# A change to a kernel

A Trainium2 kernel in raw Bass. Each change is traced through the code before it is run; then its result is given, and at the end why.

## The kernel

This version passes the check below. Parts that the changes do not touch are left out, as marked.

~~~python
from contextlib import ExitStack
import math
import concourse.bass as bass
from concourse import mybir
F32 = mybir.dt.float32
F16 = mybir.dt.float16
BF16 = mybir.dt.bfloat16
ALU = mybir.AluOpType
ACT = mybir.ActivationFunctionType
AX = mybir.AxisListType
RMAX = bass.bass_isa.ReduceOp.max
P = 128
BANK = 512
HEADS = 16
HD = 16
D = HEADS * HD
EXPERTS, RANK = 8, 8
ER = EXPERTS * RANK
ROUND = 1.5 * 2.0 ** 23
# ... lines 20 to 23 left out
ROWS = 6 * HD
MROWS = 3
HI, MID, LO, INT = range(4)
E_KEYS = ((0, INT), (HD, INT), (2 * HD + 6, INT))
E_QUERIES = ((0, HI), (HD, MID), (2 * HD + 6, LO))
M_KEYS = ((64, HI), (64 + HD, MID), (64 + 2 * HD, LO))
M_QUERIES = ((64, INT), (64 + HD, INT), (64 + 2 * HD, INT))
M_AT, IROWS = 2 * HD, 6
E_ROWS = 3 * HD + IROWS
M_ROWS = slice(64, 64 + 3 * HD)
class Shapes:
    def __init__(self, x_shape, ctx_shape):
        self.B, self.LQ, _ = x_shape
# ... lines 37 to 39 left out
        self.NK = self.B * self.LK
        self.QC = 1024
        self.QT = self.QC // P
        self.NC = self.T // self.QC
        self.KT = 126
# ... lines 45 to 49 left out
        self.WHOLE = self.NK // BANK
# ... lines 51 to 58 left out
def along(ap, axis, n):
    shape = list(ap.shape)
    return ap.unsqueeze(axis).broadcast_to(shape[:axis] + [n] + shape[axis:])
def on_all_rows(vector):
    return vector.rearrange("(a n) -> a n", a=1).broadcast_to([P, vector.shape[0]])
class Kernel:
    def __init__(self, nc, sh, w, out):
        self.nc, self.sh, self.w, self.out = nc, sh, w, out
        self.count = {}
    def link(self, eng, ins, sem):
        self.count[id(sem)] = self.count.get(id(sem), 0) + 1
        ins.then_inc(sem, 1)
        eng.wait_ge(sem, self.count[id(sem)])
    def sb(self, ctx, name, shape, dt=F32):
        return ctx.enter_context(self.nc.sbuf_tensor(name, shape, dt))
    def sem(self, ctx, name):
        return self.sems.enter_context(self.nc.semaphore(name))
    def build(self):
        nc, sh = self.nc, self.sh
        with ExitStack() as self.sems, ExitStack() as ctx:
            self.PS = ctx.enter_context(nc.psum_tensor("PS", [P, 8, BANK], F32))
            self.x = self.sb(ctx, "x", [P, sh.NT, D])
            self.idf = self.sb(ctx, "idf", [P, P])
            self.idb = self.sb(ctx, "idb", [P, P], BF16)
            self.onesf = self.sb(ctx, "onesf", [P, P])
            self.gates = self.sb(ctx, "gates", [P, 4])
            self.dv = self.sem(ctx, "dve_chain")
# ... lines 86 to 121 left out
        nc, sh, w = self.nc, self.sh, self.w
# ... lines 123 to 147 left out
    def layernorm(self, ctx, tag, xn, extra_loads=None, keep=None):
        nc, sh = self.nc, self.sh
# ... lines 150 to 180 left out
    def transpose_rows(self, tag, src, dst, dt, halves=2):
        nc, sh = self.nc, self.sh
# ... lines 183 to 186 left out
        with ExitStack() as ctx:
# ... lines 188 to 194 left out
            def _(pe):
                for b in range(banks):
                    if b >= 8:
                        pe.wait_ge(taken, before + b - 7)
                    for i in range(per):
                        c, t = jobs[per * b + i]
                        last = pe.transpose(bank(b)[:, i * P:(i + 1) * P], src[:, t, c * P:(c + 1) * P], ident[:, :])
# ... lines 202 to 209 left out
    def split3(self, v, src, hi, mid, lo, tmp):
        self.link(v, v.tensor_copy(hi, src), self.dv)
        self.link(v, v.tensor_tensor(tmp, src, hi, ALU.subtract), self.dv)
        self.link(v, v.tensor_copy(mid, tmp), self.dv)
        self.link(v, v.tensor_tensor(lo, tmp, mid, ALU.subtract), self.dv)
    def to_tokens(self, tag, srcT, W, rows=D):
        nc, sh = self.nc, self.sh
        done = None
        with nc.Block() as block:
            @block.tensor
            def _(pe):
                for t in range(sh.NT):
                    for c in range(2):
                        ins = pe.matmul(self.PS[:, t // 2, (t % 2) * D:(t % 2 + 1) * D],
# ... lines 224 to 228 left out
    def first_queries(self):
        nc, sh, w = self.nc, self.sh, self.w
        NT = sh.NT
        G = NT * HEADS
        with ExitStack() as ctx:
            xn = self.sb(ctx, "xn0", [P, NT, D])
            xT = self.sb(ctx, "xT0", [P, 2, sh.T])
            W = self.sb(ctx, "wq0", [P, 2, D])
            bq = self.sb(ctx, "bq0", [P, D])
            tmp = self.sb(ctx, "q0_tmp", [P, NT, D])
            parts = self.sb(ctx, "q0_parts", [P, 4, NT, D], BF16)
# ... lines 240 to 250 left out
            with nc.Block() as block:
                @block.vector
                def _(v):
# ... lines 254 to 257 left out
                    tg = tmp[:, :, :].rearrange("p t (h d) -> p (t h) d", d=HD)
                    self.link(v, v.tensor_reduce(st[:, 0, :], qg, AX.X, ALU.max, apply_absolute_value=True), self.dv)
                    self.link(v, v.tensor_scalar(st[:, 0, :], st[:, 0, :], 0.25 / 127.0, 1e-8, ALU.mult, ALU.max), self.dv)
                    self.link(v, v.reciprocal(st[:, 1, :], st[:, 0, :]), self.dv)
                    self.link(v, v.tensor_scalar(st[:, 1, :], st[:, 1, :], 0.25, None, ALU.mult), self.dv)
                    self.link(v, v.tensor_tensor(tg, qg, along(st[:, 1, :], 2, HD), ALU.mult), self.dv)
                    ig = parts[:, INT].rearrange("p t (h d) -> p (t h) d", d=HD)
                    self.link(v, v.tensor_scalar(ig, tg, ROUND, ROUND, ALU.add, ALU.subtract), self.dv)
                    self.link(v, v.tensor_tensor(qg, ig, along(st[:, 0, :], 2, HD), ALU.mult), self.dv)
                    self.link(v, v.tensor_copy(sqs[:, :, :], st[:, 0, :].rearrange("p (t h) -> p h t", h=HEADS)), self.dv)
                    self.split3(v, q, parts[:, HI], parts[:, MID], parts[:, LO], tmp[:, :, :])
            stored = self.sem(ctx, "q0_stored")
            for i in range(4):
                self.transpose_rows(f"_q0{i}", parts[:, i], pT[:, i], BF16)
            with nc.Block() as block:
                @block.sync
                def _(sp):
                    sp.dma_start(self.d_sq[:, 0:HEADS, :], sqs[:, :, :]).then_inc(stored, 16)
                    for i in range(4):
                        for c in range(2):
                            sp.dma_start(self.d_q0[i, 8 * c:8 * c + 8].rearrange("h d n -> (h d) n"),
                                         pT[:, i, c, :]).then_inc(stored, 16)
                    sp.wait_ge(stored, 16 * 9)
# ... lines 281 to 295 stand in the diff
            sk = self.sb(ctx, "k_scales", [P, HEADS, NKT])
# ... lines 297 to 318 stand in the diff
                sp.dma_start(W[:, :, :], w["L0_xattn_Wkv"].rearrange("(c p) n -> p c n", p=P)).then_inc(ld_w, 16)
                sp.dma_start(bkv[:, :], on_all_rows(w["L0_xattn_bkv"])).then_inc(ld_w, 16)
                def load(g):
                    n = keys(g)
# ... lines 323 to 356 stand in the diff
                    if g >= 1:
                        pe.wait_ge(kT_ready, g)
# ... lines 359 to 392 stand in the diff
                    links += 1
                    ins.then_inc(ip_chain, 1)
                    g.wait_ge(ip_chain, links)
                for i in range(NG):
                    b = i % 2
# ... lines 398 to 406 stand in the diff
                        chained(g.tensor_copy(d[:, :, :, 4:6], along(d[:, :, :, 3], 3, 2)))
                        chained(g.tensor_copy(d[:, :, :, 1], t))
                        chained(g.tensor_tensor(d[:, :, :, 0], t, d[:, :, :, 1], ALU.subtract))
                        chained(g.tensor_copy(d[:, :, :, 2], d[:, :, :, 1]))
# ... lines 411 to 470 stand in the diff
            ones = self.sb(ctx, "v_ones", [P, 2], F16)
            cs = self.sb(ctx, "v_cs", [P, 4, HEADS * VQ])
# ... lines 473 to 481 stand in the diff
            sums = self.PS[:, 0, 0:HEADS * VQ]
            flat = vq[:, :, :, :].rearrange("p h t d -> p h (t d)")
            rows = HB * VQ
# ... lines 485 to 509 stand in the diff
                    pick = lambda a: a.rearrange("p (h q) -> p h q", q=VQ)[0:n, :, g]
                    L(v.tensor_scalar(pick(cs[:, 0, :]), pick(sums), -1.0, None, ALU.mult))
                L(v.tensor_scalar(cs[:, 1, :], cs[:, 0, :], 1.0 / 16.0, None, ALU.mult))
                L(v.tensor_scalar(cs[:, 1, :], cs[:, 1, :], ROUND, ROUND, ALU.add, ALU.subtract))
                L(v.tensor_scalar(cs[:, 2, :], cs[:, 1, :], 16.0, None, ALU.mult))
                L(v.tensor_copy(hl[:, 0, :], cs[:, 2, :]))
                L(v.tensor_tensor(hl[:, 1, :], cs[:, 0, :], cs[:, 2, :], ALU.subtract))
                v.sem_inc(sums_taken, 1)
                v.wait_ge(turned, 1)
                L(v.tensor_copy(hlT[0:rows, :, :, :].rearrange("p x b n -> p (x b n)"), self.PS[0:rows, 1, :].bitcast(F16)))
                v.sem_inc(ready, 1)
            @block.gpsimd
# ... lines 522 to 534 stand in the diff
                            ins = pe.matmul(self.PS[0:n, 0, col:col + 1], flat[0:KT, h, q * P:q * P + n], ones[0:KT, 0:1],
                                            start=True, stop=True)
                    ins.then_inc(summed, 1)
                pe.wait_ge(sums_taken, 1)
                for x in range(2):
                    for b in range(HB):
                        ins = pe.transpose(self.PS[0:rows, 1, :].bitcast(F16)[:, (x * HB + b) * P:(x * HB + b + 1) * P],
                                           hl[:, x, b * rows:(b + 1) * rows], ident[:, :])
                ins.then_inc(turned, 1)
            @block.sync
            def _(sp):
                W = NKT * 2 * HD
# ... lines 547 to 557 stand in the diff
                        b, r = (h // HB, (h % HB) * VQ) if h < HEADS else (0, 0)
                        sp.dma_start(self.d_v0[h, KT + x, :].rearrange("(q n) -> q n", n=P),
                                     hlT[r:r + VQ, x, b, :]).then_inc(stored, 16)
                sp.wait_ge(stored, 16 * (17 + 2 * (HEADS + 1)))
                sp.wait_ge(sv_stored, 16)
    def first_attention(self):
        nc, sh = self.nc, self.sh
        NE, NM, NC, KT, QC, QT, PIECES = sh.NE, sh.NM, sh.NC, sh.KT, sh.QC, sh.QT, sh.PIECES
        IB = 2 * NC
# ... lines 567 to 572 left out
        QW = QC // 4
# ... lines 574 to 577 left out
        with ExitStack() as ctx:
            Kb = self.sb(ctx, "a_K", [M_ROWS.stop, 2, sh.NK], BF16)
# ... lines 580 to 583 left out
            e = self.sb(ctx, "a_e", [KT, RE, QC])
            p = self.sb(ctx, "a_p", [P, RE, QC], F16)
            sel = self.sb(ctx, "a_sel", [P, 2 * HD])
            mx = self.sb(ctx, "a_mx", [P, QT * (sh.WHOLE + 1)])
            ms = self.sb(ctx, "a_ms", [P, 4, QT])
            mparts = self.sb(ctx, "a_mparts", [P, QT, P], BF16)
            og = self.sb(ctx, "a_og", [P, 2, QW])
            init = self.sem(ctx, "a_init")
# ... lines 592 to 597 stand in the diff
            av_done, scores_m, max_done = (self.sem(ctx, n) for n in ("av_done", "scores_m", "max_done"))
            m_ready, m_split, m_turned, m_rows = (self.sem(ctx, n) for n in ("m_ready", "m_split", "m_turned", "m_rows"))
            gathered, o_stored = self.sem(ctx, "o_gathered"), [self.sem(ctx, f"o_stored{i}") for i in range(2)]
# ... lines 601 to 608 left out
            O_BANK, M_BANK = 4, 5
            def key_rows(t):
                return sh.KLAST if t == sh.KTILES - 1 else KT
            stream = [("m", 1, j) for j in range(AHEAD, NM)] + [("m", 2, j) for j in range(AHEAD)]
            order, owed = [], []
            at = 0
            for slot in range(2 * NE):
                s, y = divmod(slot, 2)
                order.append(("e", s, y))
                if (s, y) == (TURN, 1):
                    order.append(("turn",))
# ... lines 620 to 631 left out
            def _(g):
# ... lines 633 to 662 left out
                def body(it, i):
                    for s in range(NE):
                        kk = i * NE + s
                        rows = key_rows(s)
                        held(exp_done, it * (IB * NE) + kk + 1)
                        g.tensor_scalar(p[0:rows, kk % RE, :], e[0:rows, kk % RE, :], 1.0, SHIFT,
                                        ALU.mult, ALU.add).then_inc(rounded, 1)
# ... lines 670 to 678 left out
            def load_scales(sp, h, b):
                sp.dma_start(skb[:, b, :], self.d_sk[:, h, :]).then_inc(ld_k[b], 16)
                sp.dma_start(sqb[:, b, :], self.d_sq[:, h, :]).then_inc(ld_k[b], 16)
            def load_k(sp, h, b, at):
                row, part = (M_KEYS + E_KEYS)[at]
                sp.dma_start(Kb[row:row + HD, b, :], self.d_k0[part, h]).then_inc(ld_k[b], 16)
            def load_inv(sp, h, b):
                sp.dma_start(Kb[M_AT:M_AT + IROWS, b, :], self.d_inv[h]).then_inc(ld_k[b], 16)
            def load_v(sp, h, b, at):
                r = slice(at * P // V_DMAS, (at + 1) * P // V_DMAS)
                sp.dma_start(Vb[r, b, :, :].rearrange("p t d -> p (t d)"), self.d_v0[h, r, 0:sh.KTILES * 2 * HD]).then_inc(ld_v[b], 16)
            def load_q(sp, h, c, b):
                for row, part in E_QUERIES + M_QUERIES:
                    sp.dma_start(Qb[row:row + HD, b, :], self.d_q0[part, h, :, c * QC:(c + 1) * QC]).then_inc(ld_q[b], 16)
            def store_o(sp, h, c, i):
                b = i % 2
                for j in range(4):
                    at = c * QC + j * QW
                    sp.dma_start(self.d_o[0][0].rearrange("(h d) t -> h d t", d=HD)[h, :, at:at + QW],
                                 og[32 * j:32 * j + HD, b, :]).then_inc(o_stored[b], 16)
                    sp.dma_start(self.d_s[0][0].rearrange("h (a t) -> h a t", a=1)[h, :, at:at + QW],
                                 og[32 * j + HD:32 * j + HD + 1, b, :]).then_inc(o_stored[b], 16)
# ... lines 701 to 711 stand in the diff
                    sp.dma_start(self.d_k0[part, HEADS], self.d_k0[part, 0]).then_inc(spare, 16)
                    sp.dma_start(self.d_q0[part, HEADS], self.d_q0[part, 0]).then_inc(spare, 16)
                sp.dma_start(self.d_inv[HEADS], self.d_inv[0]).then_inc(spare, 16)
                sp.dma_start(self.d_sk[:, HEADS, :], self.d_sk[:, 0, :]).then_inc(spare, 16)
                sp.dma_start(self.d_sq[:, HEADS, :], self.d_sq[:, 0, :]).then_inc(spare, 16)
                def body(g, i, first):
                    n = g * IB + i
                    if not first:
                        sp.wait_ge(scores_e, (n - 1) * NE)
                        sp.sem_inc(sp_held, 1)
                    hh, cc = divmod(i + 2, NC)
                    load_q(sp, 2 * g + hh, cc, (i + 2) % 4)
                    h, b = 2 * g + 1 + i // NC, 1 - i // NC
                    if i % NC == 0:
                        if not first:
                            sp.wait_ge(exp_done, n * NE)
                            sp.sem_inc(sp_held, 1)
                        load_scales(sp, h, b)
                        load_k(sp, h, b, 0)
                    if not first:
                        sp.wait_ge(gathered, n)
                        sp.sem_inc(sp_held, 1)
                        hp, cp = divmod(i - 1, NC)
                        store_o(sp, 2 * g + hp, cp, (i - 1) % IB)
                    if i % NC == 0:
                        for at in range(1, 6):
                            sp.wait_ge(exp_done, n * NE + 8 * at)
                            sp.sem_inc(sp_held, 1)
                            load_k(sp, h, b, at)
                        sp.wait_ge(exp_done, n * NE + 48)
                        sp.sem_inc(sp_held, 1)
                        load_inv(sp, h, b)
                        for at in range(V_DMAS):
                            sp.wait_ge(exp_done, n * NE + 56 + 8 * at)
                            sp.sem_inc(sp_held, 1)
                            if at == 0 and not first:
                                sp.wait_ge(av_done, n * NE)
                                sp.sem_inc(sp_held, 1)
# ... lines 750 to 762 left out
                for b in range(2):
                    sp.wait_ge(ld_k[b], 16 * K_DMAS * (LOOPS + (b == 0)))
                    sp.wait_ge(ld_v[b], 16 * V_DMAS * (LOOPS + (b == 0)))
            @block.tensor
            def _(pe):
                def e_half(g, i, s, y, first_body):
# ... lines 769 to 776 left out
                    last = pe.matmul(self.PS[0:key_rows(s), e_bank(i, s) + y, :], Kb[0:E_ROWS, (i // NC) % 2, s * KT:s * KT + key_rows(s)],
                                     Qb[0:E_ROWS, i % 4, y * BANK:(y + 1) * BANK], start=True, stop=True)
                    if y == 1:
                        last.then_inc(scores_e, 1)
                def m_piece(g, i, ahead, j, first=False):
# ... lines 782 to 789 stand in the diff
                        last = pe.matmul(self.PS[:, M_BANK + j % sh.SLOTS, c0:c0 + wd], Qb[M_ROWS, ii % 4, t * P:(t + 1) * P],
                                         Kb[M_ROWS, (ii // NC) % 2, k0:k0 + wd], start=True, stop=True)
                    last.then_inc(scores_m, 1)
                def m_turn(g, i, bank):
# ... lines 794 to 796 left out
                    for t in range(QT):
                        last = pe.transpose(self.PS[:, bank, :].bitcast(BF16)[:, t * P:(t + 1) * P],
                                            mparts[:, t, :], self.idb[:, :])
                    last.then_inc(m_turned, 1)
                def av(g, i, t, first_ever):
                    n, kk = g * IB + i, i * NE + t
                    pe.wait_ge(rounded, g * (IB * NE) + kk + 1)
                    if t == 0:
                        if not first_ever:
                            pe.wait_ge(gathered, n)
                        if i % NC == 0:
                            pe.wait_ge(ld_v[i // NC], 16 * V_DMAS * (g + 1))
                    for j in range(4):
                        pe.matmul(self.PS[32 * j:32 * j + 32, O_BANK, 0:QW], Vb[:, i // NC, t, :],
                                  p[:, kk % RE, j * QW:(j + 1) * QW], start=(t == 0), stop=False,
                                  tile_position=(0, 32 * j), skip_group_check=True)
                    for j in range(4):
                        last = pe.matmul(self.PS[32 * j:32 * j + 32, O_BANK, 0:QW], sel[0:key_rows(t), :],
                                         e[0:key_rows(t), kk % RE, j * QW:(j + 1) * QW], start=False,
                                         stop=(t == NE - 1), tile_position=(0, 32 * j), skip_group_check=True)
                    last.then_inc(av_done, 1)
# ... lines 818 to 845 left out
            def _(a):
# ... lines 847 to 851 left out
                def rows(n, b, bank):
# ... lines 853 to 920 left out
    def project(self, layer):
        nc, sh, w = self.nc, self.sh, self.w
        NT = sh.NT
        with ExitStack() as ctx:
# ... lines 925 to 927 left out
            W = self.sb(ctx, f"wp{layer}", [P, 2, D])
            bp = self.sb(ctx, f"bp{layer}", [P, D])
# ... lines 930 to 996 left out
        self.link(v, v.tensor_reduce(scale, src, AX.X, ALU.max, apply_absolute_value=True), self.dv)
# ... lines 998 to 1002 left out
    def turn_weight(self, tag, src, dst):
        nc = self.nc
        with ExitStack() as ctx:
# ... lines 1006 to 1008 left out
            def _(pe):
                for c in range(2):
                    for t in range(2):
                        last = pe.transpose(self.PS[:, 0, (2 * c + t) * P:(2 * c + t + 1) * P], src[:, t, c * P:(c + 1) * P], self.idf[:, :])
# ... lines 1013 to 1017 left out
    def transpose_back(self, srcT, dst):
        nc, sh = self.nc, self.sh
        with ExitStack() as ctx:
# ... lines 1021 to 1023 left out
            def _(pe):
                for t in range(sh.NT):
                    for c in range(2):
                        last = pe.transpose(self.PS[:, t // 2, (t % 2) * D + c * P:(t % 2) * D + (c + 1) * P],
# ... lines 1028 to 1033 left out
    def moe(self):
        nc, sh, w = self.nc, self.sh, self.w
# ... lines 1036 to 1038 left out
        with ExitStack() as ctx:
# ... lines 1040 to 1078 left out
            with ExitStack() as c2:
# ... lines 1080 to 1085 left out
                def _(pe):
# ... lines 1087 to 1089 left out
                    for t in range(NT):
                        for c in range(2):
                            ins = pe.matmul(psu[:, t, :], xT[:, c, t * P:(t + 1) * P], A1[:, c, :], start=(c == 0), stop=(c == 1))
# ... lines 1093 to 1216 left out
        nc, sh, w = self.nc, self.sh, self.w
# ... lines 1218 to 1264 left out
        nc, sh, w = self.nc, self.sh, self.w
# ... lines 1266 to 1294 left out
                def store(b):
                    sp.wait_ge(k_parts, b + 1)
                    sp.wait_ge(v_made, b + 1)
                    for bb in ([b, NB] if b == 0 else [b]):
                        for i in range(3):
                            for c in range(2):
                                sp.dma_start(self.d_k1[i, bb, 8 * c:8 * c + 8].rearrange("h d n -> (h d) n"),
                                             kp[:, i, c, :]).then_inc(kv_stored, 16)
                        sp.dma_start(self.d_v1[bb], vv[:, :, :, :].rearrange("p t h d -> p (t h d)")).then_inc(kv_stored, 16)
                    sp.wait_ge(kv_stored, 16 * 7 * (b + 2))
# ... lines 1305 to 1367 left out
    def second_attention(self):
        nc, sh = self.nc, self.sh
        LK, KT1, LQ = sh.LK, sh.KT1, sh.LQ
        NB = sh.B
        QH = 4
        NE = KT1
        SETS = 4
# ... lines 1375 to 1379 left out
        SLOTS = 3
        AHEAD = 12
        TURN = NE - 2
        QT = LQ // P
        NT = QH * QT
        WHOLE = LK // BANK
# ... lines 1386 to 1395 left out
        NM = len(pieces)
        assert NM % SLOTS == 0 and SLOTS * LEFT <= BANK
        stream = [(1, j) for j in range(AHEAD, NM)] + [(2, j) for j in range(AHEAD)]
        order, owed, at = [], [], 0
# ... lines 1400 to 1413 left out
        with ExitStack() as ctx:
# ... lines 1415 to 1433 left out
            O_BANK, M_BANK = 4, 5
# ... lines 1435 to 1675 left out
        nc, sh, w = self.nc, self.sh, self.w
# ... lines 1677 to 1763 left out
                    def rest(t):
                        pe.wait_ge(h_ready, t + 1)
                        if t >= 1:
                            pe.wait_ge(hT_ready, t)
                        for f in range(NF):
                            ins = pe.transpose(self.PS[:, 4, :].bitcast(BF16)[:, f * P:(f + 1) * P], hb[:, t % 2, f * P:(f + 1) * P], self.idb[:, :])
                        ins.then_inc(h_turned, 1)
                        pe.wait_ge(hT_ready, t + 1)
                        if t >= 2:
                            pe.wait_ge(o_taken, t - 1)
                        for f in range(NF):
                            ins = pe.matmul(self.PS[:, 5 + t % 2, 0:D], hT[:, t % 2, f * P:(f + 1) * P], to[:, f, :],
                                            start=(f == 0), stop=(f == NF - 1))
                        ins.then_inc(o_ps, 1)
# ... lines 1778 to 1876 left out
~~~

## The check

Each version is built for the chip and then run in the instruction-level simulator with its race detector on. The run must end, and the outputs must be finite and agree with the reference within bounds. A version can fail by a data race, a semaphore race, a deadlock, NaN or inf, wrong values, a read of memory that it has not written, or a refusal by the build. The simulator fills memory that was never written with NaN and refuses most reads of bytes that still belong to an earlier tile.

## Change 1, to the kernel above

~~~diff
--- before.py
+++ after.py
@@ -281,15 +281,22 @@
     def first_keys(self):
         nc, sh, w = self.nc, self.sh, self.w
         KT, NKT = sh.KT, sh.KTILES
+        GT = 2
+        NG = NKT // GT
+        GW = GT * KT
         self.vctx = ExitStack()
         self.v_raw = self.sb(self.vctx, "v_raw", [P, NKT, D])
-        GT = 2
-        NG = NKT // GT
+        self.v_top = self.sb(self.vctx, "v_top", [P, GT, D])
         with ExitStack() as ctx:
             W = self.sb(ctx, "wkv", [P, 2, 2 * D])
             bkv = self.sb(ctx, "bkv", [P, 2 * D])
+            bt = self.sb(ctx, "bkv_rest", [P, 2, 2 * D])
+            bp = self.sb(ctx, "bkv_parts", [P, 2 * D], BF16)
+            bm = self.sb(ctx, "bkv_mid", [P, 2 * D], BF16)
+            pick = self.sb(ctx, "bkv_rows", [P, P], BF16)
             RC = 6
-            cT = self.sb(ctx, "cT", [P, RC, 2, GT * KT])
+            self.ctx_loads = [(NG - i + RC - 1) // RC for i in range(RC)]
+            cT = self.sb(ctx, "cT", [P, RC, 2, GW])
             kf = self.sb(ctx, "kf", [P, 2, GT, D])
             tmp = self.sb(ctx, "k_tmp", [P, 2, GT, D])
             tmp2 = self.sb(ctx, "k_tmp2", [P, 2, GT, D])
@@ -297,22 +304,28 @@
             rk = self.sb(ctx, "k_recip", [P, 2, GT, HEADS])
             rk_tmp = self.sb(ctx, "k_recip_tmp", [P, GT, HEADS])
             ip = self.sb(ctx, "k_recip_parts", [P, 2, GT, HEADS, IROWS], BF16)
-            iT = self.sb(ctx, "k_recip_T", [HEADS * IROWS, 2, GT * KT], BF16)
+            iT = self.sb(ctx, "k_recip_T", [HEADS * IROWS, 2, GW], BF16)
+            v_abs = self.sb(ctx, "v_abs", [P, 2, GT, D])
             parts = self.sb(ctx, "k_parts", [P, 2, 4, GT, D], BF16)
-            kT = self.sb(ctx, "k_T", [P, 2, 4, 2, GT * KT], BF16)
-            ld_w, ld_c = self.sem(ctx, "wkv_loaded"), [self.sem(ctx, f"ctx_loaded{i}") for i in range(RC)]
-            kv_ready, kv_taken = self.sem(ctx, "kv_ready"), self.sem(ctx, "kv_taken")
+            kT = self.sb(ctx, "k_T", [P, 2, 4, 2, GW], BF16)
+            ld_w = self.sem(ctx, "wkv_loaded")
+            ld_c = self.part_loaded = [self.sem(ctx, f"part_loaded{i}") for i in range(RC)]
+            bias_ready = self.sem(ctx, "bkv_split")
+            kv_ready, kv_seen, v_taken = self.sem(ctx, "kv_ready"), self.sem(ctx, "kv_seen"), self.sem(ctx, "v0_taken")
+            to_cast, cast = self.sem(ctx, "k_to_cast"), self.sem(ctx, "k_cast")
             parts_ready, parts_T = self.sem(ctx, "parts_ready"), self.sem(ctx, "parts_transposed")
             kT_ready = self.sem(ctx, "kT_ready")
             rk_ready, ip_ready, ip_chain = (self.sem(ctx, n) for n in ("rk_ready", "ip_ready", "ip_chain"))
-            sk_stored = self.sem(ctx, "sk_stored")
             stored = [self.sem(ctx, f"k_stored{i}") for i in range(2)]
             zeroed = self.sem(ctx, "k_zeroed")
             block = ctx.enter_context(nc.Block())
             def keys(g):
-                return min(GT * KT, sh.NK - g * GT * KT)
+                return min(GW, sh.NK - g * GW)
             def tiles(g):
                 return [(j, min(KT, sh.NK - (g * GT + j) * KT)) for j in range(GT)]
+            def spans(g):
+                tl = tiles(g)
+                return [(slice(0, GT), KT)] if all(n == KT for _, n in tl) else [(slice(j, j + 1), n) for j, n in tl]
             NDMA_OUT = 8 + 1
             @block.sync
             def _(sp):
@@ -323,34 +336,35 @@
                     if g >= RC:
                         sp.wait_ge(kv_ready, g - RC + 1)
                     sp.dma_start(cT[:, g % RC, :, 0:n],
-                                 w["ctxT"][:, g * GT * KT:g * GT * KT + n].rearrange("(c p) n -> p c n", p=P)
+                                 w["ctxT"][:, g * GW:g * GW + n].rearrange("(c p) n -> p c n", p=P)
                                  ).then_inc(ld_c[g % RC], 16)
                 def store(g):
                     n = keys(g)
                     sp.wait_ge(kT_ready, g + 1)
                     for i in range(4):
                         for c in range(2):
-                            sp.dma_start(self.d_k0[i, 8 * c:8 * c + 8, :, g * GT * KT:g * GT * KT + n].rearrange("h d n -> (h d) n"),
+                            sp.dma_start(self.d_k0[i, 8 * c:8 * c + 8, :, g * GW:g * GW + n].rearrange("h d n -> (h d) n"),
                                          kT[:, g % 2, i, c, 0:n]).then_inc(stored[g % 2], 16)
-                    sp.dma_start(self.d_inv[0:HEADS, :, g * GT * KT:g * GT * KT + n].rearrange("h d n -> (h d) n"),
+                    sp.dma_start(self.d_inv[0:HEADS, :, g * GW:g * GW + n].rearrange("h d n -> (h d) n"),
                                  iT[:, g % 2, 0:n]).then_inc(stored[g % 2], 16)
                 for g in range(RC - 1):
                     load(g)
                 for g in range(NG):
                     if g + RC - 1 < NG:
                         load(g + RC - 1)
-                    if g >= 1:
-                        store(g - 1)
+                    if g >= 2:
+                        store(g - 2)
+                store(NG - 2)
                 store(NG - 1)
                 sp.wait_ge(parts_ready, NG)
-                sp.dma_start(self.d_sk[:, 0:HEADS, :], sk[:, :, :]).then_inc(sk_stored, 16)
+                sp.dma_start(self.d_sk[:, 0:HEADS, :], sk[:, :, :]).then_inc(stored[0], 16)
                 for i in range(2):
-                    sp.wait_ge(stored[i], 16 * NDMA_OUT * ((NG + 1 - i) // 2))
-                sp.wait_ge(sk_stored, 16)
+                    sp.wait_ge(stored[i], 16 * (NDMA_OUT * ((NG + 1 - i) // 2) + (i == 0)))
             @block.tensor
             def _(pe):
                 pe.wait_ge(ld_w, 32)
-                pe.wait_ge(zeroed, 5)
+                pe.wait_ge(zeroed, 11)
+                pe.wait_ge(bias_ready, 3)
                 def turn(g):
                     pe.wait_ge(parts_ready, g + 1)
                     pe.wait_ge(ip_ready, g + 1)
@@ -359,34 +373,47 @@
                     for i in range(4):
                         for c in range(2):
                             for j, n in tiles(g):
-                                pe.transpose(self.PS[:, 4 + i, :].bitcast(BF16)[:, c * GT * KT + j * KT:c * GT * KT + j * KT + KT],
+                                at = ((i % 2) * 2 + c) * GW + j * KT
+                                pe.transpose(self.PS[:, 4 + i // 2, :].bitcast(BF16)[:, at:at + KT],
                                              parts[0:KT, g % 2, i, j, c * P:(c + 1) * P], self.idb[0:KT, 0:KT])
                     for j, n in tiles(g):
-                        last = pe.transpose(self.PS[0:HEADS * IROWS, 4, :].bitcast(BF16)[:, (2 * GT + j) * KT:(2 * GT + j + 1) * KT],
+                        last = pe.transpose(self.PS[0:HEADS * IROWS, 6, :].bitcast(BF16)[:, j * KT:(j + 1) * KT],
                                             ip[0:KT, g % 2, j, :, :].rearrange("p h r -> p (h r)"), self.idb[0:KT, 0:KT])
                     last.then_inc(parts_T, 1)
                 for g in range(NG):
                     pe.wait_ge(ld_c[g % RC], 16 * (g // RC + 1))
                     if g >= 2:
-                        pe.wait_ge(kv_taken, g - 1)
-                    for j, n in tiles(g):
-                        for c in range(2):
-                            last = pe.matmul(self.PS[0:n, 2 * (g % 2) + j, :], cT[:, g % RC, c, j * KT:j * KT + n],
-                                             W[:, c, :], start=(c == 0), stop=(c == 1))
+                        pe.wait_ge(kv_seen, g - 1)
+                        pe.wait_ge(v_taken, g - 1)
+                    for y in range(2):
+                        for j, n in tiles(g):
+                            kv = self.PS[0:n, 2 * (g % 2) + y, j * D:(j + 1) * D]
+                            for c in range(2):
+                                pe.matmul(kv, cT[:, g % RC, c, j * KT:j * KT + n], W[:, c, y * D:(y + 1) * D],
+                                          start=(c == 0), stop=False)
+                            last = pe.matmul(kv, pick[0:96, 0:n], bp[0:96, y * D:(y + 1) * D], start=False, stop=True)
                     last.then_inc(kv_ready, 1)
-                    if g >= 1:
-                        turn(g - 1)
+                    if g >= 2:
+                        turn(g - 2)
+                turn(NG - 2)
                 turn(NG - 1)
             @block.gpsimd
             def _(g):
+                g.memset(pick[:, :], 0.0).then_inc(zeroed, 1)
+                g.wait_ge(zeroed, 1)
+                for i in range(3):
+                    g.memset(pick[32 * i:32 * i + 1, :], 1.0).then_inc(zeroed, 1)
+                    g.wait_ge(zeroed, 2 + i)
                 g.memset(self.v_raw[:, NKT - 1, :], 0.0).then_inc(zeroed, 1)
-                g.wait_ge(zeroed, 1)
+                g.memset(self.v_top[:, :, :], 0.0).then_inc(zeroed, 1)
+                g.wait_ge(zeroed, 6)
                 g.memset(self.v_raw[96:P, :, :], 0.0).then_inc(zeroed, 1)
-                g.wait_ge(zeroed, 2)
+                g.wait_ge(zeroed, 7)
                 g.memset(parts[:, :, :, :, :], 0.0).then_inc(zeroed, 1)
                 g.memset(ip[:, :, :, :, :], 0.0).then_inc(zeroed, 1)
                 g.memset(sk[:, :, :], 1.0).then_inc(zeroed, 1)
-                g.wait_ge(zeroed, 5)
+                g.memset(kf[:, :, :, :], 0.0).then_inc(zeroed, 1)
+                g.wait_ge(zeroed, 11)
                 links = 0
                 def chained(ins):
                     nonlocal links
@@ -398,9 +425,7 @@
                     g.wait_ge(rk_ready, i + 1)
                     if i >= 2:
                         g.wait_ge(parts_T, i - 1)
-                    whole = all(n == KT for _, n in tiles(i))
-                    for s, n in [(slice(0, GT), KT)] if whole else [(slice(j, j + 1), n) for j, n in tiles(i)]:
-                        nt = s.stop - s.start
+                    for s, n in spans(i):
                         r, t, d = rk[0:n, b, s, :], rk_tmp[0:n, s, :], ip[0:n, b, s, :, :]
                         chained(g.tensor_copy(d[:, :, :, 3], r))
                         chained(g.tensor_tensor(t, r, d[:, :, :, 3], ALU.subtract))
@@ -411,60 +436,123 @@
                     g.sem_inc(ip_ready, 1)
             @block.vector
             def _(v):
-                v.wait_ge(zeroed, 5)
+                by_head = lambda ap: ap.rearrange("p t (h d) -> p t h d", d=HD)
+                v.wait_ge(zeroed, 11)
                 v.wait_ge(ld_w, 32)
-                for g in range(NG):
+                self.link(v, v.tensor_copy(bp[:, :], bkv[:, :]), self.dv)
+                self.link(v, v.tensor_tensor(bt[:, 0, :], bkv[:, :], bp[:, :], ALU.subtract), self.dv)
+                self.link(v, v.tensor_copy(bm[:, :], bt[:, 0, :]), self.dv)
+                self.link(v, v.tensor_tensor(bt[:, 1, :], bt[:, 0, :], bm[:, :], ALU.subtract), self.dv)
+                v.tensor_copy(bp[32:64, :], bm[32:64, :]).then_inc(bias_ready, 1)
+                v.tensor_copy(bp[64:96, :], bt[64:96, 1, :]).then_inc(bias_ready, 1)
+                v.wait_ge(bias_ready, 2)
+                v.sem_inc(bias_ready, 1)
+                def scales(g):
                     b = g % 2
                     v.wait_ge(kv_ready, g + 1)
-                    tl = tiles(g)
-                    rows = [(slice(0, GT), KT)] if all(n == KT for _, n in tl) else [(slice(j, j + 1), n) for j, n in tl]
-                    for s, n in rows:
-                        ps = self.PS[0:n, 2 * b + s.start:2 * b + s.stop, :]
-                        nt = s.stop - s.start
-                        self.link(v, v.tensor_tensor(kf[0:n, b, s, :], ps[:, :, 0:D],
-                                                     along(bkv[0:n, 0:D], 1, nt), ALU.add), self.dv)
-                        self.link(v, v.tensor_tensor(self.v_raw[0:n, g * GT + s.start:g * GT + s.stop, :], ps[:, :, D:2 * D],
-                                                     along(bkv[0:n, D:2 * D], 1, nt), ALU.add), self.dv)
-                    v.sem_inc(kv_taken, 1)
+                    if g >= 2:
+                        v.wait_ge(ip_ready, g - 1)
+                    for s, n in spans(g):
+                        ps = self.PS[0:n, 2 * b, :].rearrange("p (t d) -> p t d", d=D)[:, s, :]
+                        sc = sk[0:n, :, g * GT + s.start:g * GT + s.stop].rearrange("p h t -> p t h")
+                        rc = rk[0:n, b, s, :]
+                        self.link(v, v.tensor_reduce(sc, by_head(ps), AX.X, ALU.max, apply_absolute_value=True), self.dv)
+                        self.link(v, v.tensor_scalar(sc, sc, 1.0 / 127.0, 1e-8, ALU.mult, ALU.max), self.dv)
+                        self.link(v, v.reciprocal(rc, sc), self.dv)
+                        if s.stop == GT:
+                            v.sem_inc(rk_ready, 1)
+                        self.link(v, v.tensor_tensor(by_head(tmp[0:n, b, s, :]), by_head(ps), along(rc, 3, HD), ALU.mult), self.dv)
+                    v.sem_inc(kv_seen, 1)
+                def rest(g):
+                    b = g % 2
+                    v.wait_ge(cast, 2 * g + 1)
+                    for s, n in spans(g):
+                        self.link(v, v.tensor_tensor(tmp2[0:n, b, s, :], kf[0:n, b, s, :], parts[0:n, b, HI, s, :], ALU.subtract), self.dv)
+                    v.sem_inc(to_cast, 1)
+                def largest(g):
+                    v.wait_ge(v_taken, g + 1)
+                    for s, n in spans(g):
+                        top = self.v_top[0:n, s, :]
+                        self.link(v, v.tensor_tensor(top, v_abs[0:n, g % 2, s, :], top, ALU.max), self.dv)
+                def whole(g):
+                    b = g % 2
                     if g >= 2:
                         v.wait_ge(parts_T, g - 1)
-                    for s, n in rows:
-                        by_head = lambda ap: ap.rearrange("p t (h d) -> p t h d", d=HD)
-                        kg, tg = by_head(kf[0:n, b, s, :]), by_head(tmp[0:n, b, s, :])
-                        ig = by_head(parts[0:n, b, INT, s, :])
+                    for s, n in spans(g):
+                        self.link(v, v.tensor_scalar(parts[0:n, b, INT, s, :], tmp[0:n, b, s, :], ROUND, ROUND, ALU.add, ALU.subtract), self.dv)
+                def last(g):
+                    b = g % 2
+                    v.wait_ge(cast, 2 * g + 2)
+                    for s, n in spans(g):
+                        self.link(v, v.tensor_tensor(parts[0:n, b, LO, s, :], tmp2[0:n, b, s, :], parts[0:n, b, MID, s, :], ALU.subtract), self.dv)
+                    v.sem_inc(parts_ready, 1)
+                def scaled(g):
+                    b = g % 2
+                    for s, n in spans(g):
                         sc = sk[0:n, :, g * GT + s.start:g * GT + s.stop].rearrange("p h t -> p t h")
-                        rc = rk[0:n, b, s, :]
-                        self.link(v, v.tensor_reduce(sc, kg, AX.X, ALU.max, apply_absolute_value=True), self.dv)
-                        self.link(v, v.tensor_scalar(sc, sc, 1.0 / 127.0, 1e-8, ALU.mult, ALU.max), self.dv)
-                        self.link(v, v.reciprocal(rc, sc), self.dv)
-                        if s.stop == tl[-1][0] + 1:
-                            v.sem_inc(rk_ready, 1)
-                        self.link(v, v.tensor_tensor(tg, kg, along(rc, 3, HD), ALU.mult), self.dv)
-                        self.link(v, v.tensor_scalar(ig, tg, ROUND, ROUND, ALU.add, ALU.subtract), self.dv)
-                        self.link(v, v.tensor_tensor(kg, ig, along(sc, 3, HD), ALU.mult), self.dv)
-                        self.split3(v, kf[0:n, b, s, :], parts[0:n, b, HI, s, :], parts[0:n, b, MID, s, :],
-                                    parts[0:n, b, LO, s, :], tmp2[0:n, b, s, :])
-                    v.sem_inc(parts_ready, 1)
+                        self.link(v, v.tensor_tensor(by_head(kf[0:n, b, s, :]), by_head(parts[0:n, b, INT, s, :]), along(sc, 3, HD), ALU.mult), self.dv)
+                    v.sem_inc(to_cast, 1)
+                for g in range(NG):
+                    scales(g)
+                    if g >= 1:
+                        rest(g - 1)
+                    whole(g)
+                    if g >= 1:
+                        last(g - 1)
+                    scaled(g)
+                    largest(g)
+                rest(NG - 1)
+                last(NG - 1)
             @block.scalar
             def _(a):
-                for g in range(NG):
+                def high(g):
+                    a.wait_ge(to_cast, 2 * g + 1)
+                    a.activation(parts[0:KT, g % 2, HI, :, :], kf[0:KT, g % 2, :, :], ACT.Copy).then_inc(cast, 1)
+                def middle(g):
+                    a.wait_ge(to_cast, 2 * g + 2)
+                    for s, n in spans(g):
+                        ins = a.activation(parts[0:n, g % 2, MID, s, :], tmp2[0:n, g % 2, s, :], ACT.Copy)
+                    ins.then_inc(cast, 1)
+                def values(g):
+                    a.wait_ge(kv_ready, g + 1)
+                    if g >= 2:
+                        a.wait_ge(kv_seen, g)
+                    for s, n in spans(g):
+                        ps = self.PS[0:n, 2 * (g % 2) + 1, :].rearrange("p (t d) -> p t d", d=D)[:, s, :]
+                        a.activation(self.v_raw[0:n, g * GT + s.start:g * GT + s.stop, :], ps, ACT.Copy)
+                        ins = a.activation(v_abs[0:n, g % 2, s, :], ps, ACT.Abs)
+                    ins.then_inc(v_taken, 1)
+                def evacuate(g):
                     a.wait_ge(parts_T, g + 1)
                     if g >= 2:
                         a.wait_ge(stored[g % 2], 16 * NDMA_OUT * (g // 2))
-                    for i in range(4):
-                        a.activation(kT[:, g % 2, i, :, :].rearrange("p c n -> p (c n)"),
-                                     self.PS[:, 4 + i, :].bitcast(BF16)[:, 0:2 * GT * KT], ACT.Copy).then_inc(self.ac, 1)
-                    a.activation(iT[:, g % 2, :], self.PS[0:HEADS * IROWS, 4, :].bitcast(BF16)[:, 2 * GT * KT:3 * GT * KT],
-                                 ACT.Copy).then_inc(self.ac, 1)
-                    self.count[id(self.ac)] += 5
+                    for i in range(2):
+                        a.activation(kT[:, g % 2, 2 * i:2 * i + 2, :, :].rearrange("p i c n -> p (i c n)"),
+                                     self.PS[:, 4 + i, :].bitcast(BF16)[:, 0:4 * GW], ACT.Copy).then_inc(self.ac, 1)
+                    a.activation(iT[:, g % 2, :], self.PS[0:HEADS * IROWS, 6, :].bitcast(BF16)[:, 0:GW], ACT.Copy).then_inc(self.ac, 1)
+                    self.count[id(self.ac)] += 3
                     a.wait_ge(self.ac, self.count[id(self.ac)])
                     a.sem_inc(kT_ready, 1)
+                a.wait_ge(zeroed, 11)
+                for g in range(NG):
+                    if g >= 1:
+                        high(g - 1)
+                    values(g)
+                    if g >= 1:
+                        middle(g - 1)
+                    if g >= 2:
+                        evacuate(g - 2)
+                high(NG - 1)
+                middle(NG - 1)
+                evacuate(NG - 2)
+                evacuate(NG - 1)
     def first_values(self):
         nc, sh = self.nc, self.sh
         NKT, KT, VQ = sh.KTILES, sh.KT, sh.VQ
         HB = HEADS // 4
         with self.vctx, ExitStack() as ctx:
-            mx = self.sb(ctx, "v_mx", [P, D])
+            top = self.sb(ctx, "v_top_T", [P, 2])
+            spread = self.sb(ctx, "v_spread", [P, 2, P])
             amx = self.sb(ctx, "v_amx", [P, D])
             rv = self.sb(ctx, "v_r", [P, D])
             vq = self.sb(ctx, "vq", [P, HEADS // 2, NKT, 2 * HD], F16)
@@ -473,9 +561,10 @@
             hl = self.sb(ctx, "v_hl", [P, 2, HEADS * VQ], F16)
             hlT = self.sb(ctx, "v_hlT", [P, 2, HB, P], F16)
             ident = self.sb(ctx, "v_ident", [P, P], F16)
-            part_max, all_max = self.sem(ctx, "v_part_max"), self.sem(ctx, "v_all_max")
+            top_ready, top_turned = self.sem(ctx, "v_top_ready"), self.sem(ctx, "v_top_turned")
+            spread_ready, all_max = self.sem(ctx, "v_spread_ready"), self.sem(ctx, "v_all_max")
             zeroed, scaled = self.sem(ctx, "vq_zeroed"), self.sem(ctx, "v_scaled")
-            half, stored, sv_stored = self.sem(ctx, "vq_half"), self.sem(ctx, "vq_stored"), self.sem(ctx, "sv_stored")
+            done, stored, sv_stored = self.sem(ctx, "vq_done"), self.sem(ctx, "vq_stored"), self.sem(ctx, "sv_stored")
             summed, sums_taken = self.sem(ctx, "v_summed"), self.sem(ctx, "v_sums_taken")
             turned, ready = self.sem(ctx, "v_sums_turned"), self.sem(ctx, "v_sums_ready")
             block = ctx.enter_context(nc.Block())
@@ -485,25 +574,30 @@
             @block.vector
             def _(v):
                 L = lambda ins: self.link(v, ins, self.dv)
-                L(v.tensor_reduce(mx[:, :], self.v_raw[:, :, :].rearrange("p t d -> p d t"), AX.X, ALU.max,
-                                  apply_absolute_value=True))
-                v.sem_inc(part_max, 1)
+                L(v.tensor_tensor(self.v_top[:, 0, :], self.v_top[:, 0, :], self.v_top[:, 1, :], ALU.max))
+                v.sem_inc(top_ready, 1)
                 L(v.memset(cs[:, :, :], 0.0))
                 L(v.tensor_copy(ident[:, :], self.idf[:, :]))
+                v.wait_ge(top_turned, 1)
+                L(v.tensor_reduce(top[:, :], self.PS[:, 2, 0:2 * P].rearrange("p (c k) -> p c k", c=2)[:, :, 0:KT], AX.X, ALU.max))
+                for c in range(2):
+                    L(v.tensor_scalar(spread[:, c, :], self.idf[:, :], top[:, c:c + 1], None, ALU.mult))
+                v.sem_inc(spread_ready, 1)
                 v.wait_ge(all_max, 1)
-                L(v.tensor_scalar(amx[:, :], amx[:, :], 1.0 / 127.0, 1e-8, ALU.mult, ALU.max))
+                L(v.tensor_scalar(amx[:, :], self.PS[:, 3, 0:D], 1.0 / 127.0, 1e-8, ALU.mult, ALU.max))
                 v.sem_inc(scaled, 1)
                 L(v.reciprocal(rv[:, :], amx[:, :]))
-                L(v.tensor_tensor(self.v_raw[:, :, :], self.v_raw[:, :, :], along(rv[:, :], 1, NKT), ALU.mult))
                 for c in range(2):
+                    w = slice(c * P, (c + 1) * P)
+                    L(v.tensor_tensor(self.v_raw[:, :, w], self.v_raw[:, :, w], along(rv[:, w], 1, NKT), ALU.mult))
                     v.wait_ge(zeroed, 2)
-                    if c == 1:
-                        v.wait_ge(stored, 16 * 9)
-                        v.wait_ge(summed, 1)
                     for h in range(8):
+                        if c == 1:
+                            v.wait_ge(stored, 16 * 9)
+                            v.wait_ge(summed, 1)
                         L(v.tensor_scalar(vq[:, h, :, 0:HD], self.v_raw[:, :, (8 * c + h) * HD:(8 * c + h + 1) * HD],
                                           ROUND, ROUND, ALU.add, ALU.subtract))
-                    v.sem_inc(half, 1)
+                        v.sem_inc(done, 1)
                 v.wait_ge(summed, 2)
                 last = NKT * 2 * HD - (VQ - 1) * P
                 for g, n in (slice(0, VQ - 1), P), (slice(VQ - 1, VQ), last):
@@ -522,13 +616,19 @@
             def _(g):
                 g.memset(vq[:, :, :, :], 0.0).then_inc(zeroed, 1)
                 g.memset(ones[:, :], 1.0).then_inc(zeroed, 1)
-                g.wait_ge(part_max, 1)
-                g.partition_all_reduce(amx[:, :], mx[:, :], P, RMAX).then_inc(all_max, 1)
+                g.wait_ge(zeroed, 2)
             @block.tensor
             def _(pe):
+                pe.wait_ge(top_ready, 1)
                 for c in range(2):
-                    pe.wait_ge(half, c + 1)
+                    ins = pe.transpose(self.PS[:, 2, c * P:(c + 1) * P], self.v_top[:, 0, c * P:(c + 1) * P], self.idf[:, :])
+                ins.then_inc(top_turned, 1)
+                pe.wait_ge(spread_ready, 1)
+                pe.matmul(self.PS[:, 3, 0:D], self.onesf[:, :], spread[:, :, :].rearrange("p c k -> p (c k)"),
+                          start=True, stop=True).then_inc(all_max, 1)
+                for c in range(2):
                     for h in range(8):
+                        pe.wait_ge(done, 8 * c + h + 1)
                         for q in range(VQ):
                             n = min(P, NKT * 2 * HD - q * P)
                             col = (8 * c + h) * VQ + q
@@ -547,11 +647,11 @@
                 sp.wait_ge(scaled, 1)
                 sp.dma_start(self.d_sv.rearrange("(a n) -> a n", a=1), amx[0:1, :]).then_inc(sv_stored, 16)
                 for c in range(2):
-                    sp.wait_ge(half, c + 1)
                     for h in range(8):
+                        sp.wait_ge(done, 8 * c + h + 1)
                         sp.dma_start(self.d_v0[8 * c + h, 0:KT, 0:W], flat[0:KT, h, :]).then_inc(stored, 16)
-                    if c == 0:
-                        sp.dma_start(self.d_v0[HEADS, 0:KT, 0:W], flat[0:KT, 0, :]).then_inc(stored, 16)
+                        if c == 0 and h == 0:
+                            sp.dma_start(self.d_v0[HEADS, 0:KT, 0:W], flat[0:KT, 0, :]).then_inc(stored, 16)
                 sp.wait_ge(ready, 1)
                 for x in range(2):
                     for h in range(HEADS + 1):
@@ -592,6 +692,8 @@
             ld_k = [self.sem(ctx, f"k_loaded{b}") for b in range(2)]
             ld_v = [self.sem(ctx, f"v_loaded{b}") for b in range(2)]
             ld_q = [self.sem(ctx, f"q_loaded{b}") for b in range(4)]
+            FIRST = 5
+            ld_first, FIRST_LOADED = self.part_loaded, [16 * (self.ctx_loads[i] + 3) for i in range(FIRST)]
             spare = self.sem(ctx, "spare_head_written")
             scores_e, exp_done = self.sem(ctx, "scores_e"), self.sem(ctx, "exp_done")
             rounded = self.sem(ctx, "rounded")
@@ -701,11 +803,18 @@
             @block.sync
             def _(sp):
                 load_q(sp, 0, 0, 0)
+                for i in range(FIRST):
+                    k0, k1 = i * sh.WHOLE // FIRST * BANK, (i + 1) * sh.WHOLE // FIRST * BANK if i < FIRST - 1 else sh.NK
+                    for row, part in M_KEYS:
+                        sp.dma_start(Kb[row:row + HD, 0, k0:k1], self.d_k0[part, 0, :, k0:k1]).then_inc(ld_first[i], 16)
                 load_scales(sp, 0, 0)
-                for at in range(6):
+                for at in range(3, 6):
                     load_k(sp, 0, 0, at)
                 load_inv(sp, 0, 0)
                 load_q(sp, 0, 1, 1)
+                for i in range(FIRST):
+                    sp.wait_ge(ld_first[i], FIRST_LOADED[i])
+                sp.sem_inc(ld_k[0], 16 * 3)
                 for at in range(V_DMAS):
                     load_v(sp, 0, 0, at)
                 for part in range(4):
@@ -782,8 +891,10 @@
                     n, ii = g * IB + i + ahead, i + ahead
                     if j == 0:
                         pe.wait_ge(ld_q[ii % 4], 16 * Q_DMAS * (g + ii // 4 + 1))
-                        if ii % NC == 0:
+                        if ii % NC == 0 and not first:
                             pe.wait_ge(ld_k[(ii // NC) % 2], 16 * K_DMAS * (g + ii // NC // 2 + 1))
+                    if first and j in range(0, sh.WHOLE, sh.WHOLE // FIRST):
+                        pe.wait_ge(ld_first[j // (sh.WHOLE // FIRST)], FIRST_LOADED[j // (sh.WHOLE // FIRST)])
                     if not (first and j < sh.SLOTS):
                         pe.wait_ge(max_done, n * NM + j + 1 - sh.SLOTS)
                     for t, k0, wd, c0 in PIECES[j][0]:
~~~

### Trace

1. Hunks in diff order.
- `first_keys` setup: `GW`=252; new `v_top`, `bt`, `bp`, `bm`, `pick`, `v_abs`; `ctx_loads`.
- Semaphores: `part_loaded` (6), `bias_ready`, `kv_seen`, `v_taken`, `to_cast`, `cast`; `sk_stored` goes.
- sync: stores lag by two groups; the `sk` store counts on `stored[0]`.
- tensor: K in bank 2(g%2), V in the next; bias as a third matmul; transposes in banks 4, 5, 6.
- gpsimd: `zeroed` reaches 11. vector: split into `scales`, `rest`, `whole`, `last`, `scaled`, `largest`. scalar: takes casts, values and evacuation.
- `first_values`: maximum by transpose and ones-matmul in banks 2 and 3; per-head `done`.
- `first_attention`: the first M-key loads in five pieces on the reused semaphores; the first `ld_k` wait on PE goes.

2. Do the `zeroed` counts add up? `pick` 1, three rows 4, `v_raw` tail 5, `v_top` 6, wait 6, `v_raw[96:P]` 7, then `parts` 8, `ip` 9, `sk` 10, `kf` 11. PE, vector and scalar wait for 11, so ACT's write of `v_raw[0:126]` follows the overlapping memset. The overlap of `v_raw[:, NKT-1]` with rows 96 up is ordered by the wait for 6.

3. Bias. `bp` = bf16(bias), `bm` the middle part, `bt[:,1]` the rest. After linked instructions, rows 32:64 and 64:96 are overwritten; `bias_ready` goes 1, 2, then 3. PE waits for 3. `pick[0:96]` has ones on rows 0, 32 and 64, so the product adds high, middle and low. Both operands of that matmul are bf16, on the same 96 partitions. `start=(c==0)` then False, False: one group. j=0 and j=1 share a bank, but j=0 closes before j=1 starts; the Trainium skill's PSUM page says only bits are cleared, not data, so the finished columns survive.

4. Banks 0 to 3. At g=2 PE waits `kv_seen`≥1 and `v_taken`≥1: `scales(0)` and `values(0)` are done. Vector reads bank 2b, scalar bank 2b+1, never the same one. The two ACT reads carry one increment on the later one; the PSUM page calls the ScalarE queue strict FIFO, with engine-attached updates at completion. Closed.

5. Transposes. `at` peaks at 3*252+126=882, ending at 1008 of 1024 bf16 columns. Offsets are even, so whole words. Bank 6 holds 252 columns on 48 rows. Evacuation reads 4*GW=1008 in order (i, c, n), matching `kT[:, b, 2i:2i+2]`. Banks 4 to 6 are rewritten after `kT_ready`≥g.

6. Buffers of the vector/scalar exchange. `scaled(0)` gives `to_cast` 1, `high(0)` gives `cast` 1, `rest(0)` waits for 1 and gives 2, `middle(0)` gives 2, `last(0)` waits for 2, then `parts_ready` 1; `scaled(1)` gives 3. General g: 2g+1 and 2g+2 agree. `high(g)` overwrites `parts` HI of g-2: `whole(g)` has waited `parts_T`≥g-1 before `scaled(g)` signals. `kf[b]` is last read in `rest(g-2)`, after `high(g-2)`. `tmp2[b]` was read by `middle(g-2)`, waited in `last(g-2)`. `rk[b]` waits `ip_ready`≥g-1.

7. Is `v_abs[b]` overwritten early? `values(g)` waits `kv_seen`≥g, made by `scales(g-1)`, which comes after `largest(g-2)`. Safe. At the partial tile `high` reads `kf[0:KT]` beyond n: memset or group g-2's data, finite, and the stores cut at `keys(g)`.

8. Deadlock. At trip g PE does kv(g), then `turn(g-2)`, which needs `last(g-2)` from vector trip g-1 and `kT_ready` g-2 from `evacuate(g-3)` in scalar trip g-1. Vector `whole(g)` needs `turn(g-2)`; `last(g-1)` needs `middle(g-1)`, which needs `rest(g-1)`, earlier in the same vector trip. No edge goes back. Tail: `turn(NG-2)` and `evacuate(NG-2)` come before `turn(NG-1)`; `evacuate(NG-1)` needs `store(NG-3)`, in SP's last loop trip. No cycle.

9. `stored[0]` gets the `sk` increment only after `store(NG-1)` waited `kT_ready` NG, so no `evacuate` wait can be met by it. The final count has the +1. `ac` counts three per call, as issued.

10. `first_values`. `v_top` rows 126 and 127 stay 0; the reduce takes 0:KT. `spread` is diag(top) and `onesf` sums it to every partition, giving the channel maximum. The writer of `onesf` is in left-out lines. GpSimd touches no PSUM. `v_top` is fp32, its identity too. `amx` is read by SP after `scaled`. Banks 2 and 3 are apart from 0 and 1.

11. `done` runs to 16. First half: nine stores, so 144 is complete before c=1 writes `vq`; a tenth store needs `done` 9, made after that wait. The repeated waits are already met. The total of 17+34 stores is unchanged. `ones` reaches PE through vector's `zeroed` wait and `done`.

12. `first_attention` counts. Semaphore i got ceil((NG-i)/6) context loads, which `ctx_loads` gives, plus three; every wait asks for the full sum. `self.sem` enters `self.sems`, so the handles outlive `first_keys`. `ld_k[0]`: scales 2, E keys 3, inverse 1, plus `sem_inc` of 48, nine loads in all as before. SP adds 48 only after all fifteen piece loads.

13. Do piece edges agree with PE's waits? The edges are i*WHOLE//5 and the waits j//(WHOLE//5). For WHOLE=20 both are 0, 4, 8, 12, 16, and the last piece runs to NK. For WHOLE=16, j=15 would index `FIRST_LOADED[5]` and fail. The shapes are left out, but SP waits of `exp_done` at 56+8*at within one query piece suggest NE above 64, in line with WHOLE near 20. The order of `PIECES` is left out too.

14. Does removing PE's first `ld_k` wait leave `e_half` uncovered? It reads `Kb[0:E_ROWS]`, rows of the E keys and inverse. Its waits (769 to 776) are left out. The max rows in `Qb` must come first, and scaling them plausibly reads `sqb`, loaded on the same `ld_k[0]`; a reader that waits for the full 144 orders E keys through `m_rows`. If that reader relied on PE's old wait, a race would follow. The printed lines do not decide it.

15. Space. Growth in `first_keys` is `v_top` 2 KiB, `bt` 4, `bp`+`bm` 2, `v_abs` 4, `pick` 0.25; with about 84 KiB of `v_raw` and the other buffers printed the sum is well below 208 KiB.

16. All printed counts, banks and buffer reuses close. The riskiest access is `e_half`'s first read of `Kb`, dependent on an unseen wait, though `sp.sem_inc(ld_k[0], 16 * 3)` keeps the full count for such a wait. Next is the divisibility of WHOLE. A pass is forecast, with a data race as the main alternative.

Verdict before the run: it passes the check (chance of passing: 70 in 100).

### Result

The version passed the check. It also gave the right result on a Trainium2 chip.

## Why change 1 passed

A near version failed with a data race:

~~~text
PsumBankConflict: PSUM bank conflict (core 0): Activation READ(PS) and the earlier DVE READ(PS) both use PSUM bank 0, partitions 0-31, and nothing orders them: the earlier instruction is DVE instruction #67 and engine Activation is only synchronized with DVE instructions through #66.
Prior Instruction I-3538 : DVE TensorReduce wait:S[kv_ready]>=1 out=[dt.float32@k_scales_set:[[1632, 126], [1, 2], [102, 16]]] in=[dt.float32@PS_set:[[4096, 126], [512, 2], [16, 16], [1, 16]]] op=AluOpType.max axis=AxisListType.X apply_absolute_value=True  update:S[dve_chain]++1
[cut]
~~~

From that version to this one:

~~~diff
--- before.py
+++ after.py
@@ -386,9 +386,11 @@
                         pe.wait_ge(kv_seen, g - 1)
                         pe.wait_ge(v_taken, g - 1)
-                    for j, n in tiles(g):
-                        for c in range(2):
-                            pe.matmul(self.PS[0:n, 2 * (g % 2) + j, :], cT[:, g % RC, c, j * KT:j * KT + n],
-                                      W[:, c, :], start=(c == 0), stop=False)
-                        last = pe.matmul(self.PS[0:n, 2 * (g % 2) + j, :], pick[0:96, 0:n], bp[0:96, :], start=False, stop=True)
+                    for y in range(2):
+                        for j, n in tiles(g):
+                            kv = self.PS[0:n, 2 * (g % 2) + y, j * D:(j + 1) * D]
+                            for c in range(2):
+                                pe.matmul(kv, cT[:, g % RC, c, j * KT:j * KT + n], W[:, c, y * D:(y + 1) * D],
+                                          start=(c == 0), stop=False)
+                            last = pe.matmul(kv, pick[0:96, 0:n], bp[0:96, y * D:(y + 1) * D], start=False, stop=True)
                     last.then_inc(kv_ready, 1)
                     if g >= 2:
@@ -452,13 +454,13 @@
                         v.wait_ge(ip_ready, g - 1)
                     for s, n in spans(g):
-                        ps = self.PS[0:n, 2 * b + s.start:2 * b + s.stop, :]
+                        ps = self.PS[0:n, 2 * b, :].rearrange("p (t d) -> p t d", d=D)[:, s, :]
                         sc = sk[0:n, :, g * GT + s.start:g * GT + s.stop].rearrange("p h t -> p t h")
                         rc = rk[0:n, b, s, :]
-                        self.link(v, v.tensor_reduce(sc, by_head(ps[:, :, 0:D]), AX.X, ALU.max, apply_absolute_value=True), self.dv)
+                        self.link(v, v.tensor_reduce(sc, by_head(ps), AX.X, ALU.max, apply_absolute_value=True), self.dv)
                         self.link(v, v.tensor_scalar(sc, sc, 1.0 / 127.0, 1e-8, ALU.mult, ALU.max), self.dv)
                         self.link(v, v.reciprocal(rc, sc), self.dv)
                         if s.stop == GT:
                             v.sem_inc(rk_ready, 1)
-                        self.link(v, v.tensor_tensor(by_head(tmp[0:n, b, s, :]), by_head(ps[:, :, 0:D]), along(rc, 3, HD), ALU.mult), self.dv)
+                        self.link(v, v.tensor_tensor(by_head(tmp[0:n, b, s, :]), by_head(ps), along(rc, 3, HD), ALU.mult), self.dv)
                     v.sem_inc(kv_seen, 1)
                 def rest(g):
@@ -517,5 +519,5 @@
                         a.wait_ge(kv_seen, g)
                     for s, n in spans(g):
-                        ps = self.PS[0:n, 2 * (g % 2) + s.start:2 * (g % 2) + s.stop, D:2 * D]
+                        ps = self.PS[0:n, 2 * (g % 2) + 1, :].rearrange("p (t d) -> p t d", d=D)[:, s, :]
                         a.activation(self.v_raw[0:n, g * GT + s.start:g * GT + s.stop, :], ps, ACT.Copy)
                         ins = a.activation(v_abs[0:n, g % 2, s, :], ps, ACT.Abs)
~~~

The likeliest break was the two engines that now read the K/V product. For g=0 and g=1, `scales(g)` on Vector and `values(g)` on Scalar wait only for `kv_ready`; `kv_seen` is waited for from g=2 and covers only group g-1. Nothing orders the two reads of one group.

In the near version each token tile held K and V side by side in one bank, so both engines read banks 2b and 2b+1. Its message names a DVE TensorReduce waiting `S[kv_ready]>=1`, with `[512, 2]` in its input spanning two banks, against an Activation read of bank 0. The Activation instruction is not printed; it is likely the first `a.activation` of `values(0)`.

In this version `2 * (g % 2) + y` puts K of both tiles in bank 2b and V in 2b+1. Vector reads `self.PS[0:n, 2 * b, :]`, Scalar `2 * (g % 2) + 1`. PE returns to a pair only after `kv_seen` and `v_taken` reach g-1.

The deciding rule comes from the message, and the Trainium skill's PSUM page agrees: two engines in one bank and quadrant collide, reads against reads included. The near version on a chip: not run.

The trace in hindsight. The forecast was right. Step 4 decided it: "Vector reads bank 2b, scalar bank 2b+1, never the same one".

Step 5 is false in "on 48 rows": `HEADS * IROWS` is 16 × 6, so bank 6 holds its 252 columns on 96 rows; nothing in the verdict hangs on it.

Step 13 is false in "WHOLE near 20": the message's step of 102 per head in `k_scales` gives NKT=102, so NK is 12727 to 12852 and `WHOLE` 24 or 25. With 24, `range(0, 24, 4)` reaches index 5 of five entries; the version built, so it is 25.

Step 15 is false in "about 84 KiB of v_raw": 102 × 256 × 4 = 104448 bytes, 102 KiB.

Step 14 guessed at left-out waits before `e_half`; the pass settles that doubt for the simulator, as it does the divisibility of `WHOLE`. Step 10 rested on a left-out writer of `onesf`.

To carry over. When a PSUM result's evacuation is split between Vector and Scalar with no wait between them, list the banks each instruction touches for the same group; disjoint columns of one bank are not enough, even for two reads.
